# A change to a kernel

A Trainium2 kernel in raw Bass. Each change is traced through the code before it is run; then its result is given, and at the end why.

## The inputs

From the reference program:

~~~python
kernel_name = 'mk_hybrid_d1_jaxref_r8_b79f65'
~~~

The reference program's inputs, by name, type and shape:

~~~text
L0_attn_a_x: float32 [1, 2048, 128]
L0_attn_a_Wq: float32 [128, 128]
L0_attn_a_Wk: float32 [128, 128]
L0_attn_a_Wv: float32 [128, 128]
L0_attn_a_Wo: float32 [128, 128]
L0_attn_b_Wq: float32 [256, 128]
L0_attn_b_Wkv_down: float32 [64, 128]
L0_attn_b_Wk_up: float32 [256, 64]
L0_attn_b_Wv_up: float32 [256, 64]
L0_attn_b_Wo: float32 [128, 256]
L0_ffn_wi_w: float32 [512, 128]
L0_ffn_wo_w: float32 [128, 512]
L0_ffn_lora_As: float32 [8, 16, 128]
L0_ffn_lora_Bs: float32 [8, 512, 16]
L0_ffn_top_k_indices: int32 [2]
L0_ffn_top_k_values: float32 [2]
~~~

## The kernel

This version passes the check below. Lines that stand in the diff are not repeated here, as marked.

~~~python
import numpy as np
import concourse.bass as bass
from concourse import mybir
from contextlib import ExitStack
def build(nc, x_in, a_wqT, a_wkT, a_wv, a_woT, b_wqT, b_wdT, b_wkT, b_wvT, b_woT,
          wiT, woT, lora_a, lora_bT, top_idx, top_val, row_expert, out):
    f32, f16, i32 = mybir.dt.float32, mybir.dt.float16, mybir.dt.int32
    ALU, ACT, AX = mybir.AluOpType, mybir.ActivationFunctionType, mybir.AxisListType.X
    ds = bass.ds
    P = 128
    N, D = x_in.shape
    TT = N // P
    BK = 512
    TB = BK // P
    NB = TT // TB
    EPS = 1e-5
# ... lines 17 to 22 stand in the diff
    NCH = N // QC
    QT = QC // P
# ... lines 25 to 33 stand in the diff
    E2 = 2
    ER = lora_a.shape[0]
    ctx = ExitStack()
    with ctx:
        def sb(name, shape, dt=f32):
            return ctx.enter_context(nc.sbuf_tensor(name, shape, dt))
        def sem(name):
            return ctx.enter_context(nc.semaphore(name))
        x = sb("x", [P, TT, D])
        awq, awk, awv, awo = (sb(n, [P, D]) for n in ("awq", "awk", "awv", "awo"))
        bwq, bwd, bwk = sb("bwq", [P, H * HD]), sb("bwd", [P, LR]), sb("bwk", [LR, H * HD])
        bwv, bwo = sb("bwv", [LR, H * HD]), sb("bwo", [P, HG, D])
        wi, wo = sb("wi", [P, F]), sb("wo", [P, FT, D])
        la, lb = sb("la", [ER, D]), sb("lb", [ER, F])
        idx_i, rowx = sb("idx_i", [ER, E2], i32), sb("rowx", [ER, 1])
        tv = sb("tv", [P, E2])
        ident, zero16 = sb("ident", [P, P]), sb("zero16", [P, BK], f16)
        ones = sb("ones", [P, HD])
        idx_f, pick = sb("idx_f", [ER, E2]), sb("pick", [ER, E2])
        lbx = sb("lbx", [ER, E2, F])
# ... lines 54 to 59 stand in the diff
        cmat, t1, zs = sb("cmat", [P, D]), sb("t1", [P, D]), sb("zs", [P, D])
        zmax, zsum, zrec = sb("zmax", [P, 1]), sb("zsum", [P, 1]), sb("zrec", [P, 1])
        ze, zn = sb("ze", [P, D]), sb("zn", [P, D])
        ntm, mix = sb("ntm", [P, D]), sb("mix", [P, D])
        r0, r1 = sb("r0", [P, 2, BK]), sb("r1", [P, 2, BK])
# ... lines 65 to 123 stand in the diff
            for b in range(NB):
                sp.wait_ge(s_xf, NB + b + 2)
                sp.dma_start(nat(out)[:, b * TB:(b + 1) * TB, :], x[:, b * TB:(b + 1) * TB, :]).then_inc(s_out, 16)
            sp.wait_ge(s_out, 16 * NB)
        @block.gpsimd
        def _(gp):
            gp.memset(ident[:, :], 0.0).then_inc(s_gp, 1)
            gp.wait_ge(s_gp, 1)
            gp.affine_select(out=ident[:, :], in_=ident[:, :], compare_op=ALU.not_equal, fill=1.0,
                             base=0, pattern=[[-1, P]], channel_multiplier=1).then_inc(s_const, 1)
            gp.memset(ones[:, :], 1.0).then_inc(s_const, 1)
            gp.memset(zero16[:, :], 0.0).then_inc(s_const, 1)
            gp.wait_ge(s_const, 3)
            gp.memset(Ks[SK:SR, :, :], 1.0).then_inc(s_ones, 1)
            gp.wait_ge(s_ones, 1)
            gp.wait_ge(s_az, 3)
            blocks = zs[:, :].rearrange("p (b j) -> p b j", j=AD)
            gp.affine_select(out=blocks, in_=blocks, compare_op=ALU.is_ge, fill=-1e30, base=0,
                             pattern=[[-AD, A_HEADS], [0, AD]], channel_multiplier=1).then_inc(s_gp, 1)
# ... lines 143 to 158 stand in the diff
        def _(act):
            for dst, src in ((la, lora_a), (lb, lora_bT), (wi, wiT)):
                act.dma_start(dst[:, :], src).then_inc(s_wf, 16)
            act.dma_start(wo[:, :, :], woT.rearrange("(t p) d -> p t d", p=P)).then_inc(s_wf, 16)
            act.dma_start(rowx[:, :], row_expert).then_inc(s_wf, 16)
            act.dma_start(idx_i[:, :], top_idx.partition_broadcast(ER)).then_inc(s_wf, 16)
            act.dma_start(tv[:, :], top_val.partition_broadcast(P)).then_inc(s_wf, 16)
# ... lines 166 to 174 stand in the diff
                    for ft in range(FT):
                        act.wait_ge(s_hid, c * FT + (k * NB * FT + ft + 1))
# ... lines 177 to 190 stand in the diff
            for n in range(2 * HG * NB):
                act.wait_ge(s_qk, n + 1)
                act.copy(high[:, n // NB, (n % NB) * BK:(n % NB + 1) * BK], ps[:, n % 4, :]).then_inc(s_hi, 1)
            for n in range(KB // 2):
# ... lines 195 to 220 stand in the diff
            chain = [0]
            def link(ins):
# ... lines 223 to 284 stand in the diff
            dve.wait_ge(s_ze, 1)
# ... lines 286 to 392 stand in the diff
                for t in range(b * TB, (b + 1) * TB):
                    last = mm(ps[:, b, (t % TB) * P:(t % TB + 1) * P], hT[:, t * P:(t + 1) * P], mix[:, :],
# ... lines 395 to 401 stand in the diff
            pe.wait_ge(s_xf, NB + 1)
            transposed(2)
            pe.wait_ge(s_hT, 3 * NB)
            pe.wait_ge(s_wb, 16 * 5)
            for b in range(NB):
# ... lines 407 to 414 stand in the diff
                   start=True, stop=True).then_inc(s_qk, 1)
            for n in range(KB // 2):
                if n >= 4:
                    pe.wait_ge(s_vc, n - 3)
                for k in range(2):
                    kb = 2 * n + k
                    last = mm(ps[:, 4 + n % 4, k * H * HD:(k + 1) * H * HD], latT[:, kb * P:(kb + 1) * P], bwv[:, :],
                              start=True, stop=True)
# ... lines 423 to 437 stand in the diff
                pe.transpose(ps[0:H * QT, MB0, 0:P], mcol[:, :], ident[:, :]).then_inc(s_mT, 1)
            def score_exp(chunk, p, u):
# ... lines 440 to 518 stand in the diff
    import concourse.bacc as bacc
    from concourse.bass_utils import run_bass_kernel_spmd
    a = {k: np.asarray(v) for k, v in inputs.items()}
    T = lambda v: np.ascontiguousarray(v.T)
    x = a["L0_attn_a_x"]
    experts, rank, d = a["L0_ffn_lora_As"].shape
    f = a["L0_ffn_lora_Bs"].shape[1]
    arrays = {
        "x_in": np.ascontiguousarray(x.reshape(-1, d)),
        "a_wqT": T(a["L0_attn_a_Wq"]), "a_wkT": T(a["L0_attn_a_Wk"]),
        "a_wv": np.ascontiguousarray(a["L0_attn_a_Wv"]), "a_woT": T(a["L0_attn_a_Wo"]),
        "b_wqT": T(a["L0_attn_b_Wq"]), "b_wdT": T(a["L0_attn_b_Wkv_down"]),
        "b_wkT": T(a["L0_attn_b_Wk_up"]), "b_wvT": T(a["L0_attn_b_Wv_up"]), "b_woT": T(a["L0_attn_b_Wo"]),
        "wiT": T(a["L0_ffn_wi_w"]), "woT": T(a["L0_ffn_wo_w"]),
        "lora_a": np.ascontiguousarray(a["L0_ffn_lora_As"].reshape(experts * rank, d)),
        "lora_bT": np.ascontiguousarray(a["L0_ffn_lora_Bs"].transpose(0, 2, 1).reshape(experts * rank, f)),
        "top_idx": np.ascontiguousarray(a["L0_ffn_top_k_indices"]),
        "top_val": np.ascontiguousarray(a["L0_ffn_top_k_values"]),
        "row_expert": np.repeat(np.arange(experts, dtype=np.float32), rank)[:, None],
    }
    nc = bacc.Bacc("TRN2", target_bir_lowering=False, num_devices=1)
    aps = [nc.dram_tensor(k, v.shape, mybir.dt.from_np(v.dtype), kind="ExternalInput").ap() for k, v in arrays.items()]
    out = nc.dram_tensor("out", arrays["x_in"].shape, mybir.dt.float32, kind="ExternalOutput").ap()
    build(nc, *aps, out)
    r = run_bass_kernel_spmd(nc, [arrays], core_ids=[0])
    return r.results[0]["out"].reshape(x.shape)
~~~

## The check

Each version is built for the chip and then run in the instruction-level simulator with its race detector on. The run must end, and the outputs must be finite and agree with the reference within bounds. A version can fail by a data race, a semaphore race, a deadlock, NaN or inf, wrong values, a read of memory that it has not written, or a refusal by the build. The simulator fills memory that was never written with NaN and refuses most reads of bytes that still belong to an earlier tile.

## Change 1, to the kernel above

~~~diff
--- before.py
+++ after.py
@@ -17,6 +17,7 @@
     A_HEADS = 16
     AD = D // A_HEADS
     H, HD, LR = 8, 32, b_wdT.shape[1]
+    HPG = 4
     HG = 2
     SCALE = float(HD) ** -0.5
     QC = 256
@@ -25,9 +26,10 @@
     KB = N // P
     KP = KB // 2
     SK = 3 * HD
-    MROW = 16 * 2 * QT
+    MROW = 16 * 2
     SR = SK + 2
     U = 8
+    SUM_SLOT = 5
     NM, NE = 2, 4
     F = wiT.shape[1]
     FT = F // P
@@ -54,6 +56,7 @@
         weff = sb("weff", [P, E2, F])
         stats, mean = sb("stats", [P, TT, 6]), sb("mean", [P, TT])
         std, rstd = sb("std", [P, TT]), sb("rstd", [P, TT])
+        diff, shift = sb("diff", [P, TT]), sb("shift", [P, TT])
         wide = sb("wide", [P, 2, N])
         h = wide[:, 0, :].rearrange("p (t d) -> p t d", d=D)
         hT = wide[:, 1, :]
@@ -65,59 +68,65 @@
         r = sb("r", [P, FT, BK])
         latT = sb("latT", [LR, N])
         high, low = sb("high", [P, 2 * HG, N], f16), sb("low", [P, 2 * HG, N], f16)
-        Qs, Ks = sb("Qs", [P, H, N], f16), sb("Ks", [P, H, N], f16)
+        Qs, Ks = sb("Qs", [P, NCH, H, QC], f16), sb("Ks", [P, H, N], f16)
         V = sb("V", [P, KB, H * HD])
         vst = sb("vst", [P, HG, 2, P])
         prob = high[:, :, :].bitcast(f32).rearrange("p s (h q) -> p (s h) q", q=QC).rearrange("p (k h) q -> p k h q", k=2)
         pair = low[:, 0:2, :].bitcast(f32).rearrange("p s (h q) -> p (s h) q", q=QC)
         mpart, mcol = sb("mpart", [P, H, U]), sb("mcol", [P, H * QT])
         mh, ml = sb("mh", [H * QT, P], f16), sb("ml", [H * QT, P], f16)
-        oraw, osum = sb("oraw", [P, BK]), sb("osum", [P, BK])
+        oraw, osum, orec = sb("oraw", [P, BK]), sb("osum", [P, BK]), sb("orec", [P, BK])
         oT = wide
         ps = ctx.enter_context(nc.psum_tensor("ps", [P, 8, BK], f32))
         MB0, EB0, OB, SB = 0, NM, NM + NE, NM + NE + 1
-        s_x, s_wa, s_wf, s_wb, s_out = (sem(n) for n in ("s_x", "s_wa", "s_wf", "s_wb", "s_out"))
-        s_gp, s_dv, s_ac = sem("s_gp"), sem("s_dv"), sem("s_ac")
+        s_in = [sem(f"s_in{b}") for b in range(NB)]
+        s_wa, s_wf, s_wb, s_out = (sem(n) for n in ("s_wa", "s_wf", "s_wb", "s_out"))
+        s_gp, s_dv, s_shift = sem("s_gp"), sem("s_dv"), sem("s_shift")
         s_const, s_pick, s_weffp, s_weff = sem("s_const"), sem("s_pick"), sem("s_weffp"), sem("s_weff")
-        NLN = 4
         s_st, s_ve = sem("s_st"), sem("s_ve")
         s_std, s_h, s_tr, s_hT = sem("s_std"), sem("s_h"), sem("s_tr"), sem("s_hT")
         s_ap, s_az, s_am = sem("s_ap"), sem("s_az"), sem("s_am")
         s_ze, s_mask = sem("s_ze"), sem("s_mask")
         s_mixp, s_x1 = sem("s_mixp"), sem("s_x1")
-        s_hid, s_r0, s_r1, s_r, s_y, s_xf = (sem(n) for n in ("s_hid", "s_r0", "s_r1", "s_r", "s_y", "s_xf"))
+        s_hid, s_r0, s_r1, s_r, s_dn, s_xf = (sem(n) for n in ("s_hid", "s_r0", "s_r1", "s_r", "s_dn", "s_xf"))
         s_lat, s_latc, s_qk, s_hi, s_lo, s_vp, s_vc = (sem(n) for n in ("s_lat", "s_latc", "s_qk", "s_hi", "s_lo", "s_vp", "s_vc"))
-        s_stack, s_ones = sem("s_stack"), sem("s_ones")
+        s_stack, s_lows, s_ones = [sem(f"s_stack{g}") for g in range(HG)], sem("s_lows"), sem("s_ones")
         s_sm, s_maxed, s_mcol, s_mT, s_mneg, s_mrow = (sem(n) for n in ("s_sm", "s_maxed", "s_mcol", "s_mT", "s_mneg", "s_mrow"))
         s_se, s_p, s_pv, s_pair, s_sum, s_vst = (sem(n) for n in ("s_se", "s_p", "s_pv", "s_pair", "s_sum", "s_vst"))
-        s_acc, s_evac, s_oT = sem("s_acc"), sem("s_evac"), sem("s_oT")
+        s_evac, s_orec, s_oT = sem("s_evac"), sem("s_orec"), sem("s_oT")
+        s_norm = sem("s_norm")
         s_wop, s_x3 = sem("s_wop"), sem("s_x3")
         block = ctx.enter_context(nc.Block())
+        K_HIGH, K_LOW, Q_HIGH, Q_LOW = (0, 2), 1, (0, 1), 2
+        def stack_of(n, row, hd):
+            rows = slice(row * HD, (row + 1) * HD)
+            return Qs[rows, :, hd, :] if n else Ks[rows, hd, :]
         nat = lambda t: t.rearrange("(t p) d -> p t d", p=P)
         @block.sync
         def _(sp):
             for b in range(NB):
-                sp.dma_start(x[:, b * TB:(b + 1) * TB, :], nat(x_in)[:, b * TB:(b + 1) * TB, :]).then_inc(s_x, 16)
+                sp.dma_start(x[:, b * TB:(b + 1) * TB, :], nat(x_in)[:, b * TB:(b + 1) * TB, :]).then_inc(s_in[b], 16)
             for dst, src in ((awk, a_wkT), (awq, a_wqT), (awv, a_wv), (awo, a_woT)):
                 sp.dma_start(dst[:, :], src).then_inc(s_wa, 16)
             for dst, src in ((bwq, b_wqT), (bwd, b_wdT), (bwk, b_wkT), (bwv, b_wvT)):
                 sp.dma_start(dst[:, :], src).then_inc(s_wb, 16)
             sp.dma_start(bwo[:, :, :], b_woT.rearrange("(g p) d -> p g d", p=P)).then_inc(s_wb, 16)
-            for n, (stack, parts) in enumerate(((Ks, (high, low, high)), (Qs, (high, high, low)))):
-                for g in range(HG):
-                    slot = n * HG + g
+            for g in range(HG):
+                for n, (stack, rows) in enumerate(((Ks, K_HIGH), (Qs, Q_HIGH))):
+                    slot = 2 * g + n
                     sp.wait_ge(s_hi, NB * (slot + 1))
-                    sp.wait_ge(s_lo, NB * (slot + 1))
-                    for hh in range(H // HG):
-                        for row, part in enumerate(parts):
-                            sp.dma_start(stack[row * HD:(row + 1) * HD, g * 4 + hh, :],
-                                         part[hh * HD:(hh + 1) * HD, slot, :]).then_inc(s_stack, 16)
+                    for hh in range(HPG):
+                        for row in rows:
+                            dst = stack_of(n, row, HPG * g + hh)
+                            src = high[hh * HD:(hh + 1) * HD, slot, :]
+                            if n:
+                                src = src.rearrange("r (c q) -> r c q", q=QC)
+                            sp.dma_start(dst, src).then_inc(s_stack[g], 16)
             def max_rows(chunk):
                 sp.wait_ge(s_mneg, 2 * chunk + 2)
                 for row, part in ((SK, mh), (SK + 1, ml)):
-                    for t in range(QT):
-                        sp.dma_start(Qs[row:row + 1, :, ds(chunk * QC + t * P, P)],
-                                     part[t * H:(t + 1) * H, :]).then_inc(s_mrow, 16)
+                    dst = Qs[row:row + 1, ds(chunk, 1), :, :].rearrange("o c h q -> o (c h q)")
+                    sp.dma_start(dst, part[:, :]).then_inc(s_mrow, 16)
             max_rows(0)
             with sp.Fori(0, NCH - 1) as c:
                 max_rows(c + 1)
@@ -143,16 +152,15 @@
             gp.wait_ge(s_gp, 2)
             gp.affine_select(out=blocks, in_=blocks, compare_op=ALU.is_ge, fill=-1e30, base=AD - 1,
                              pattern=[[AD, A_HEADS], [0, AD]], channel_multiplier=-1).then_inc(s_mask, 1)
-            gp.wait_ge(s_stack, 16 * 2 * H * 3)
+            gp.wait_ge(s_lows, 2 * HG)
             gp.sem_inc(s_pair, HG)
-            G4 = 4
             with gp.Fori(0, NCH) as c:
                 with gp.Fori(0, KP) as p:
                     n = c * KP + p
                     for g in range(HG):
                         gp.wait_ge(s_p, n * U + (NE + 4 * g + 4))
                         gp.wait_ge(s_sum, n * HG + (g + 1))
-                        hs = slice(g * G4, (g + 1) * G4)
+                        hs = slice(g * HPG, (g + 1) * HPG)
                         gp.tensor_tensor(pair[:, hs, :], prob[:, 0, hs, :], prob[:, 1, hs, :],
                                          ALU.add).then_inc(s_pair, 1)
         @block.scalar
@@ -166,9 +174,13 @@
             def ln(k):
                 act.wait_ge(s_ve, k + 1)
                 act.activation(std[:, :], std[:, :], ACT.Sqrt).then_inc(s_std, 1)
-            def transposed(k):
-                for b in range(0, NB, 2):
+                act.wait_ge(s_shift, k + 1)
+                for t in range(TT // 2, TT):
+                    act.activation(h[:, t, :], x[:, t, :], ACT.Identity, bias=shift[:, t:t + 1],
+                                   scale=rstd[:, t:t + 1]).then_inc(s_norm, 1)
+                for b in range(NB // 2, NB):
                     act.wait_ge(s_tr, NB * k + b + 1)
+                    act.wait_ge(s_hT, NB * k + b)
                     act.copy(hT[:, b * BK:(b + 1) * BK], ps[:, b, :]).then_inc(s_hT, 1)
             def ffn(k):
                 with act.Fori(0, NB) as c:
@@ -177,14 +189,11 @@
                         act.wait_ge(s_r, c * FT + (k * NB * FT + ft + 1))
                         act.activation(r0[:, ft % 2, :], ps[:, 2 * (ft % 2), :], ACT.Relu).then_inc(s_r0, 1)
             ln(0)
-            transposed(0)
             act.wait_ge(s_am, 1)
             act.activation(ze[:, :], zs[:, :], ACT.Exp, bias=zmax[:, :], accum_out=zsum[:, :]).then_inc(s_ze, 1)
             ln(1)
-            transposed(1)
             ffn(0)
             ln(2)
-            transposed(2)
             for b in range(NB):
                 act.wait_ge(s_lat, b + 1)
                 act.copy(latT[:, b * BK:(b + 1) * BK], ps[0:LR, 4 + b, :]).then_inc(s_latc, 1)
@@ -195,26 +204,37 @@
                 act.wait_ge(s_vp, n + 1)
                 act.copy(V[:, 2 * n:2 * n + 2, :].rearrange("p a b -> p (a b)"), ps[:, 4 + n % 4, :]).then_inc(s_vc, 1)
             act.sem_inc(s_p, NE)
-            with act.Fori(0, NCH) as c:
-                with act.Fori(0, KP) as p:
-                    n = c * KP + p
-                    for u in range(U):
-                        g, k, hp = u // 4, (u // 2) % 2, u % 2
-                        if u % 4 == 0:
-                            act.wait_ge(s_pair, n * HG + (g + 1))
-                        if u % 2 == 0:
-                            act.wait_ge(s_pv, n * 4 + (2 * g + k + 1))
-                        if u % 4 == 2:
-                            act.copy(vst[:, g, :, :], V[:, ds(p * 2, 2), g * P:(g + 1) * P]).then_inc(s_vst, 1)
-                        act.wait_ge(s_se, n * U + (u + 1))
-                        hs = slice(4 * g + 2 * hp, 4 * g + 2 * hp + 2)
-                        act.activation(prob[:, k, hs, :].rearrange("p a b -> p (a b)"), ps[:, EB0 + u % NE, :],
-                                       ACT.Exp, scale=SCALE).then_inc(s_p, 1)
-                act.wait_ge(s_acc, c + 1)
-                act.wait_ge(s_oT, c * HG + HG)
+            act.preload_act_table(ACT.Exp)
+            def exponentials(chunk, p, between=None):
+                n = chunk * KP + p
+                for u in range(U):
+                    g, k, hp = u // 4, (u // 2) % 2, u % 2
+                    if u % 4 == 0:
+                        act.wait_ge(s_pair, n * HG + (g + 1))
+                    if u % 2 == 0:
+                        act.wait_ge(s_pv, n * 4 + (2 * g + k + 1))
+                    if u % 4 == 2:
+                        act.copy(vst[:, g, :, :], V[:, ds(p * 2, 2), g * P:(g + 1) * P]).then_inc(s_vst, 1)
+                    act.wait_ge(s_se, n * U + (u + 1))
+                    hs = slice(HPG * g + 2 * hp, HPG * g + 2 * hp + 2)
+                    act.activation(prob[:, k, hs, :].rearrange("p a b -> p (a b)"), ps[:, EB0 + u % NE, :],
+                                   ACT.Exp, scale=SCALE).then_inc(s_p, 1)
+                    if between and u == SUM_SLOT:
+                        between()
+            def evacuate(chunk):
+                act.wait_ge(s_sum, chunk * HG * KP + (HG * KP + HG))
+                act.wait_ge(s_oT, chunk * HG + HG)
+                act.copy(osum[:, :], ps[:, SB, :]).then_inc(s_evac, 1)
                 act.copy(oraw[:, :], ps[:, OB, :]).then_inc(s_evac, 1)
+            exponentials(0, 0)
+            with act.Fori(0, NCH - 1) as c:
+                with act.Fori(1, KP) as p:
+                    exponentials(c, p)
+                exponentials(c + 1, 0, lambda: evacuate(c))
+            with act.Fori(1, KP) as p:
+                exponentials(NCH - 1, p)
+            evacuate(NCH - 1)
             ln(3)
-            transposed(3)
             ffn(1)
         @block.vector
         def _(dve):
@@ -223,62 +243,75 @@
                 chain[0] += 1
                 ins.then_inc(s_dv, 1)
                 dve.wait_ge(s_dv, chain[0])
+            def statistics(b):
+                for j in range(TB):
+                    t = ds(b * TB + j, 1)
+                    dve.bn_stats(stats[:, t, :], x[:, t, :]).then_inc(s_st, 1)
             def ln(k):
-                UN = 4
-                with dve.Fori(0, TT // UN) as q:
-                    for j in range(UN):
-                        dve.bn_stats(stats[:, ds(q * UN + j, 1), :], x[:, ds(q * UN + j, 1), :]).then_inc(s_st, 1)
                 dve.wait_ge(s_st, TT * (k + 1))
                 even, odd = stats[:, :, 1], stats[:, :, 4]
-                link(dve.tensor_tensor(mean[:, :], even, odd, ALU.add))
-                link(dve.tensor_tensor(std[:, :], even, odd, ALU.subtract))
-                link(dve.tensor_tensor(std[:, :], std[:, :], std[:, :], ALU.mult))
-                link(dve.scalar_tensor_tensor(std[:, :], std[:, :], D / 4.0, stats[:, :, 2], ALU.mult, ALU.add))
-                link(dve.tensor_tensor(std[:, :], std[:, :], stats[:, :, 5], ALU.add))
-                link(dve.tensor_scalar(mean[:, :], mean[:, :], 0.5, None, ALU.mult))
+                dve.tensor_tensor(mean[:, :], even, odd, ALU.add).then_inc(s_dv, 1)
+                dve.tensor_tensor(std[:, :], stats[:, :, 2], stats[:, :, 5], ALU.add).then_inc(s_dv, 1)
+                chain[0] += 2
+                link(dve.tensor_tensor(diff[:, :], even, odd, ALU.subtract))
+                dve.tensor_scalar(mean[:, :], mean[:, :], 0.5, None, ALU.mult).then_inc(s_dv, 1)
+                chain[0] += 1
+                link(dve.tensor_tensor(diff[:, :], diff[:, :], diff[:, :], ALU.mult))
+                link(dve.scalar_tensor_tensor(std[:, :], diff[:, :], D / 4.0, std[:, :], ALU.mult, ALU.add))
                 dve.tensor_scalar(std[:, :], std[:, :], 1.0 / D, EPS, ALU.mult, ALU.add).then_inc(s_ve, 1)
                 dve.wait_ge(s_std, k + 1)
                 link(dve.reciprocal(rstd[:, :], std[:, :]))
-                with dve.Fori(0, TT // UN) as q:
-                    for j in range(UN):
-                        t = ds(q * UN + j, 1)
-                        dve.tensor_scalar(h[:, t, :], x[:, t, :], mean[:, t], rstd[:, t],
-                                          ALU.subtract, ALU.mult).then_inc(s_h, 1)
-            def transposed(k):
-                for b in range(1, NB, 2):
+                dve.scalar_tensor_tensor(shift[:, :], mean[:, :], -1.0, rstd[:, :], ALU.mult, ALU.mult).then_inc(s_shift, 1)
+                for t in range(TT // 2):
+                    dve.tensor_scalar(h[:, t, :], x[:, t, :], mean[:, t:t + 1], rstd[:, t:t + 1],
+                                      ALU.subtract, ALU.mult).then_inc(s_h, 1)
+                for b in range(NB // 2):
                     dve.wait_ge(s_tr, NB * k + b + 1)
                     dve.tensor_copy(hT[:, b * BK:(b + 1) * BK], ps[:, b, :]).then_inc(s_hT, 1)
             def ffn(k):
-                with dve.Fori(0, NB) as c:
-                    for ft in range(FT):
-                        n = c * FT + (k * NB * FT + ft)
-                        dve.wait_ge(s_hid, n + 1)
-                        dve.tensor_scalar(r1[:, ft % 2, :], ps[:, 2 * (ft % 2) + 1, :], 0.0, tv[:, 1:2],
-                                          ALU.max, ALU.mult).then_inc(s_r1, 1)
-                        dve.wait_ge(s_r1, n + 1)
-                        dve.wait_ge(s_r0, n + 1)
-                        dve.wait_ge(s_y, c + (k * NB + 1))
-                        dve.scalar_tensor_tensor(r[:, ft, :], r0[:, ft % 2, :], tv[:, 0:1], r1[:, ft % 2, :],
-                                                 ALU.mult, ALU.add).then_inc(s_r, 1)
-                    dve.wait_ge(s_y, c + (k * NB + 2))
+                def mix_experts(c, ft):
+                    n = c * FT + (k * NB * FT + ft)
+                    dve.wait_ge(s_hid, n + 1)
+                    dve.tensor_scalar(r1[:, ft % 2, :], ps[:, 2 * (ft % 2) + 1, :], 0.0, tv[:, 1:2],
+                                      ALU.max, ALU.mult).then_inc(s_r1, 1)
+                    dve.wait_ge(s_r1, n + 1)
+                    dve.wait_ge(s_r0, n + 1)
+                    dve.wait_ge(s_dn, n + 1)
+                    dve.scalar_tensor_tensor(r[:, ft, :], r0[:, ft % 2, :], tv[:, 0:1], r1[:, ft % 2, :],
+                                             ALU.mult, ALU.add).then_inc(s_r, 1)
+                def add_result(c):
+                    dve.wait_ge(s_dn, c * FT + (k * NB * FT + 2 * FT))
                     xs = x[:, ds(c * TB, TB), :].rearrange("p a b -> p (a b)")
                     dve.tensor_tensor(xs, ps[:, 4, :], xs, ALU.add).then_inc(s_xf, 1)
+                    if k == 0:
+                        dve.wait_ge(s_xf, c + 2)
+                        statistics(c)
+                mix_experts(0, 0)
+                with dve.Fori(0, NB - 1) as c:
+                    for ft in range(1, FT):
+                        mix_experts(c, ft)
+                    mix_experts(c + 1, 0)
+                    add_result(c)
+                for ft in range(1, FT):
+                    mix_experts(NB - 1, ft)
+                add_result(NB - 1)
+            for b in range(NB):
+                dve.wait_ge(s_in[b], 16)
+                statistics(b)
+            ln(0)
             dve.wait_ge(s_wf, 16 * 7)
             link(dve.tensor_copy(idx_f[:, :], idx_i[:, :]))
             link(dve.tensor_scalar(pick[:, :], idx_f[:, :], rowx[:, 0:1], None, ALU.is_equal))
             for e in range(E2):
                 dve.tensor_scalar(lbx[:, e, :], lb[:, :], pick[:, e:e + 1], None, ALU.mult).then_inc(s_pick, 1)
-            for e in range(E2):
-                dve.wait_ge(s_weffp, e + 1)
-                dve.tensor_tensor(weff[:, e, :], ps[:, 6 + e, :], wi[:, :], ALU.add).then_inc(s_weff, 1)
-            dve.wait_ge(s_x, 16 * NB)
-            ln(0)
-            transposed(0)
             for n, dst in enumerate((cmat, t1)):
                 dve.wait_ge(s_ap, n + 1)
                 dve.tensor_copy(dst[:, :], ps[:, 4 + n, 0:D]).then_inc(s_az, 1)
             dve.wait_ge(s_ap, 3)
-            dve.tensor_scalar(zs[:, :], ps[:, 6, 0:D], float(AD) ** -0.5, None, ALU.mult).then_inc(s_az, 1)
+            dve.tensor_scalar(zs[:, :], ps[:, 4, 0:D], float(AD) ** -0.5, None, ALU.mult).then_inc(s_az, 1)
+            for e in range(E2):
+                dve.wait_ge(s_weffp, e + 1)
+                dve.tensor_tensor(weff[:, e, :], ps[:, 6 + e, :], wi[:, :], ALU.add).then_inc(s_weff, 1)
             dve.wait_ge(s_mask, 1)
             link(dve.reduce_max(zrec[:, :], zs[:, :], axis=AX))
             dve.tensor_scalar(zmax[:, :], zrec[:, :], -1.0, None, ALU.mult).then_inc(s_am, 1)
@@ -286,107 +319,161 @@
             dve.wait_ge(s_am, 1)
             link(dve.reciprocal(zrec[:, :], zsum[:, :]))
             dve.tensor_scalar(zn[:, :], ze[:, :], zrec[:, 0:1], None, ALU.mult).then_inc(s_az, 1)
-            for n, dst in enumerate((ntm, mix)):
+            for n, (dst, bank) in enumerate(((ntm, 5), (mix, 4))):
                 dve.wait_ge(s_ap, n + 4)
-                dve.tensor_copy(dst[:, :], ps[:, 4 + n, 0:D]).then_inc(s_az, 1)
+                dve.tensor_copy(dst[:, :], ps[:, bank, 0:D]).then_inc(s_az, 1)
             for b in range(NB):
                 dve.wait_ge(s_mixp, b + 1)
                 xs = x[:, b * TB:(b + 1) * TB, :].rearrange("p a b -> p (a b)")
                 dve.tensor_tensor(xs, ps[:, b, :], xs, ALU.add).then_inc(s_x1, 1)
-            dve.wait_ge(s_x1, NB)
+                dve.wait_ge(s_x1, b + 1)
+                statistics(b)
             dve.sem_inc(s_r, 2)
             ln(1)
-            transposed(1)
             ffn(0)
-            dve.wait_ge(s_xf, NB + 1)
             ln(2)
-            transposed(2)
             for n in range(2 * HG * NB):
                 cols = slice((n % NB) * BK, (n % NB + 1) * BK)
                 dve.wait_ge(s_hi, n + 1)
                 dve.tensor_tensor(low[:, n // NB, cols], ps[:, n % 4, :], high[:, n // NB, cols],
                                   ALU.subtract).then_inc(s_lo, 1)
+                if n % NB == NB - 1:
+                    slot = n // NB
+                    g, of_q = slot // 2, slot % 2
+                    dve.wait_ge(s_lo, n + 1)
+                    for hh in range(HPG):
+                        dst = stack_of(of_q, Q_LOW if of_q else K_LOW, HPG * g + hh)
+                        src = low[hh * HD:(hh + 1) * HD, slot, :]
+                        if of_q:
+                            src = src.rearrange("r (c q) -> r c q", q=QC)
+                        last = dve.tensor_copy(dst, src)
+                    last.then_inc(s_lows, 1)
             dve.sem_inc(s_maxed, NM)
             dve.sem_inc(s_oT, HG)
-            def maxima(chunk):
-                with dve.Fori(0, H) as hd:
-                    for u in range(U):
-                        dve.wait_ge(s_sm, chunk * H * U + (hd * U + (u + 1)))
-                        dve.reduce_max(mpart[:, ds(hd, 1), u:u + 1], ps[:, MB0 + u % NM, :], axis=AX).then_inc(s_maxed, 1)
+            def maxima(chunk, hd, units=range(U)):
+                for u in units:
+                    dve.wait_ge(s_sm, chunk * H * U + (hd * U + (u + 1)))
+                    dve.reduce_max(mpart[:, ds(hd, 1), u:u + 1], ps[:, MB0 + u % NM, :], axis=AX).then_inc(s_maxed, 1)
+            def columns(chunk):
                 dve.wait_ge(s_maxed, chunk * H * U + (H * U + NM))
-                dve.reduce_max(mcol[:, :].rearrange("p (t h) -> p t h", t=QT),
-                               mpart[:, :, :].rearrange("p h (t j) -> p t h j", t=QT),
+                dve.reduce_max(mcol[:, :], mpart[:, :, :].rearrange("p h (t j) -> p (h t) j", t=QT),
                                axis=AX).then_inc(s_mcol, 1)
+            def split(chunk):
                 dve.wait_ge(s_mT, chunk + 1)
                 dve.wait_ge(s_mrow, chunk * MROW)
                 mT = ps[0:H * QT, MB0, 0:P]
                 dve.tensor_scalar(mh[:, :], mT, -1.0, None, ALU.mult).then_inc(s_mneg, 1)
                 dve.wait_ge(s_mneg, chunk * 2 + 1)
                 dve.scalar_tensor_tensor(ml[:, :], mT, -1.0, mh[:, :], ALU.mult, ALU.subtract).then_inc(s_mneg, 1)
-            def evacuate(chunk):
-                dve.wait_ge(s_acc, chunk + 1)
-                dve.wait_ge(s_oT, chunk * HG + HG)
-                dve.reciprocal(osum[:, :], ps[:, SB, :]).then_inc(s_evac, 1)
+            RP = BK // U
+            def reciprocals(chunk, piece):
+                dve.wait_ge(s_evac, chunk * 2 + 3)
+                dve.reciprocal(orec[:, ds(piece * RP, RP)], osum[:, ds(piece * RP, RP)]).then_inc(s_orec, 1)
+            def normalise(chunk):
                 dve.wait_ge(s_evac, chunk * 2 + 4)
+                dve.wait_ge(s_orec, chunk * U + U)
                 for g in range(HG):
                     dve.tensor_tensor(oT[:, g, ds(chunk * QC, QC)], oraw[:, g * QC:(g + 1) * QC],
-                                      osum[:, g * QC:(g + 1) * QC], ALU.mult).then_inc(s_oT, 1)
-            maxima(0)
-            with dve.Fori(0, NCH - 1) as c:
-                maxima(c + 1)
-                evacuate(c)
-            evacuate(NCH - 1)
+                                      orec[:, g * QC:(g + 1) * QC], ALU.mult).then_inc(s_oT, 1)
+            def with_maxima(c, of_last):
+                with dve.Fori(2, H) as hd:
+                    maxima(c + 1, hd)
+                    if of_last:
+                        reciprocals(c - 1, hd - 2)
+                columns(c + 1)
+                maxima(c + 2, 0, range(0, 2))
+                split(c + 1)
+                maxima(c + 2, 0, range(2, U))
+                if of_last:
+                    reciprocals(c - 1, H - 2)
+                    reciprocals(c - 1, H - 1)
+                    normalise(c - 1)
+                maxima(c + 2, 1)
+            with dve.Fori(0, H) as hd:
+                maxima(0, hd)
+            columns(0)
+            maxima(1, 0, range(0, 2))
+            split(0)
+            maxima(1, 0, range(2, U))
+            maxima(1, 1)
+            with_maxima(0, False)
+            with dve.Fori(1, NCH - 1) as c:
+                with_maxima(c, True)
+            for chunk in (NCH - 2, NCH - 1):
+                for piece in range(U):
+                    reciprocals(chunk, piece)
+                normalise(chunk)
             for b in range(NB):
                 dve.wait_ge(s_wop, b + 1)
                 xs = x[:, b * TB:(b + 1) * TB, :].rearrange("p a b -> p (a b)")
                 dve.tensor_tensor(xs, ps[:, b, :], xs, ALU.add).then_inc(s_x3, 1)
-            dve.wait_ge(s_x3, NB)
+                dve.wait_ge(s_x3, b + 1)
+                statistics(b)
             ln(3)
-            transposed(3)
             ffn(1)
         @block.tensor
         def _(pe):
             mm = pe.matmul
-            def transposed(k):
+            def transposed(k, then=None):
                 for b in range(NB):
-                    pe.wait_ge(s_h, TT * k + (b + 1) * TB)
+                    half = NB // 2
+                    if b < half:
+                        pe.wait_ge(s_h, TT // 2 * k + (b + 1) * TB)
+                    else:
+                        pe.wait_ge(s_norm, TT // 2 * k + (b - half + 1) * TB)
                     for t in range(TB):
                         last = pe.transpose(ps[:, b, t * P:(t + 1) * P], h[:, b * TB + t, :], ident[:, :])
                     last.then_inc(s_tr, 1)
+                    if then:
+                        then(b)
             def ffn(k):
-                pe.wait_ge(s_hT, NB * (k * 2 + 2))
-                with pe.Fori(0, NB) as c:
-                    for ft in range(FT):
-                        pe.wait_ge(s_r, c * FT + (k * NB * FT + ft + 1))
-                        for e in range(E2):
-                            last = mm(ps[:, 2 * (ft % 2) + e, :], weff[:, e, ft * P:(ft + 1) * P],
-                                      hT[:, ds(c * BK, BK)], start=True, stop=True)
-                        last.then_inc(s_hid, 1)
-                    pe.wait_ge(s_r, c * FT + (k * NB * FT + FT + 2))
-                    pe.wait_ge(s_xf, c + (k * NB + 1))
+                def hidden(c, ft):
+                    pe.wait_ge(s_hT, c + (k * 2 * NB + NB + 1))
+                    pe.wait_ge(s_r, c * FT + (k * NB * FT + ft + 1))
+                    for e in range(E2):
+                        last = mm(ps[:, 2 * (ft % 2) + e, :], weff[:, e, ft * P:(ft + 1) * P],
+                                  hT[:, ds(c * BK, BK)], start=True, stop=True)
+                    last.then_inc(s_hid, 1)
+                def down(c, ft):
+                    pe.wait_ge(s_r, c * FT + (k * NB * FT + ft + 3))
+                    if ft == 0:
+                        pe.wait_ge(s_xf, c + (k * NB + 1))
                     for t in range(TB):
-                        for ft in range(FT):
-                            last = mm(ps[:, 4, t * P:(t + 1) * P], r[:, ft, t * P:(t + 1) * P], wo[:, ft, :],
-                                      start=(ft == 0), stop=(ft == FT - 1))
-                    last.then_inc(s_y, 1)
+                        last = mm(ps[:, 4, t * P:(t + 1) * P], r[:, ft, t * P:(t + 1) * P], wo[:, ft, :],
+                                  start=(ft == 0 and t == 0), stop=(ft == FT - 1), skip_group_check=True)
+                    last.then_inc(s_dn, 1)
+                def chunk(c, more):
+                    for ft in range(1, FT):
+                        hidden(c, ft)
+                        down(c, ft - 1)
+                    if more:
+                        hidden(c + 1, 0)
+                    down(c, FT - 1)
+                hidden(0, 0)
+                with pe.Fori(0, NB - 1) as c:
+                    chunk(c, True)
+                chunk(NB - 1, False)
             pe.wait_ge(s_const, 3)
-            for e in range(E2):
+            def lora(e):
                 pe.wait_ge(s_pick, e + 1)
                 mm(ps[:, 6 + e, :], la[:, :], lbx[:, e, :], start=True, stop=True).then_inc(s_weffp, 1)
-            transposed(0)
+            def gram(b):
+                for t in range(b * TB, (b + 1) * TB):
+                    last = mm(ps[:, 4, 0:D], h[:, t, :], h[:, t, :], start=(t == 0), stop=(t == TT - 1))
+                if b == NB - 1:
+                    last.then_inc(s_ap, 1)
+            transposed(0, gram)
             pe.wait_ge(s_wa, 64)
-            for t in range(TT):
-                last = mm(ps[:, 4, 0:D], h[:, t, :], h[:, t, :], start=(t == 0), stop=(t == TT - 1))
-            last.then_inc(s_ap, 1)
             pe.wait_ge(s_az, 1)
             mm(ps[:, 5, 0:D], cmat[:, :], awk[:, :], start=True, stop=True).then_inc(s_ap, 1)
+            lora(0)
             pe.wait_ge(s_az, 2)
-            pe.wait_ge(s_weff, E2)
-            mm(ps[:, 6, 0:D], t1[:, :], awq[:, :], start=True, stop=True).then_inc(s_ap, 1)
+            mm(ps[:, 4, 0:D], t1[:, :], awq[:, :], start=True, stop=True).then_inc(s_ap, 1)
+            lora(1)
             pe.wait_ge(s_az, 4)
-            mm(ps[:, 4, 0:D], zn[:, :], awv[:, :], start=True, stop=True).then_inc(s_ap, 1)
+            mm(ps[:, 5, 0:D], zn[:, :], awv[:, :], start=True, stop=True).then_inc(s_ap, 1)
             pe.wait_ge(s_az, 5)
-            mm(ps[:, 5, 0:D], ntm[:, :], awo[:, :], start=True, stop=True).then_inc(s_ap, 1)
+            mm(ps[:, 4, 0:D], ntm[:, :], awo[:, :], start=True, stop=True).then_inc(s_ap, 1)
             pe.wait_ge(s_az, 6)
             pe.wait_ge(s_hT, NB)
             for b in range(NB):
@@ -395,7 +482,8 @@
                               start=True, stop=True)
                 last.then_inc(s_mixp, 1)
             pe.wait_ge(s_x1, NB)
-            pe.sem_inc(s_y, 1)
+            pe.sem_inc(s_dn, FT)
+            pe.wait_ge(s_weff, E2)
             pe.sem_inc(s_xf, 1)
             transposed(1)
             ffn(0)
@@ -407,8 +495,9 @@
                 mm(ps[0:LR, 4 + b, :], bwd[:, :], hT[:, b * BK:(b + 1) * BK], start=True, stop=True).then_inc(s_lat, 1)
             pe.wait_ge(s_latc, NB)
             for n in range(2 * HG * NB):
-                g, b = (n // NB) % HG, n % NB
-                w, rhs = (bwk, latT) if n < HG * NB else (bwq, hT)
+                slot, b = n // NB, n % NB
+                g, of_q = slot // 2, slot % 2
+                w, rhs = (bwq, hT) if of_q else (bwk, latT)
                 if n >= 4:
                     pe.wait_ge(s_lo, n - 3)
                 mm(ps[:, n % 4, :], w[:, g * P:(g + 1) * P], rhs[:, b * BK:(b + 1) * BK],
@@ -423,15 +512,14 @@
                 last.then_inc(s_vp, 1)
             pe.wait_ge(s_vc, KB // 2)
             pe.wait_ge(s_lo, 2 * HG * NB)
-            pe.wait_ge(s_ones, 1)
-            pe.wait_ge(s_stack, 16 * 2 * H * 3)
             pe.sem_inc(s_pv, 4)
             pe.sem_inc(s_sum, HG)
-            pe.sem_inc(s_evac, 0 + 2)
+            pe.sem_inc(s_evac, 2)
             def score_max(chunk, hd, u):
                 t, j = u // 4, u % 4
                 pe.wait_ge(s_maxed, chunk * H * U + (hd * U + (u + 1)))
-                mm(ps[:, MB0 + u % NM, :], Qs[0:SK, ds(hd, 1), ds(chunk * QC + t * P, P)],
+                at = chunk if isinstance(chunk, int) else chunk % NCH
+                mm(ps[:, MB0 + u % NM, :], Qs[0:SK, ds(at, 1), ds(hd, 1), t * P:(t + 1) * P],
                    Ks[0:SK, ds(hd, 1), j * BK:(j + 1) * BK], start=True, stop=True).then_inc(s_sm, 1)
             def max_transpose(chunk):
                 pe.wait_ge(s_mcol, chunk + 1)
@@ -440,79 +528,98 @@
                 g, k, hp = u // 4, (u // 2) % 2, u % 2
                 pe.wait_ge(s_p, (chunk * KP + p) * U + (u + 1))
                 for a in range(2):
-                    hd = 4 * g + 2 * hp + a
+                    hd = HPG * g + 2 * hp + a
                     last = mm(ps[:, EB0 + u % NE, a * QC:(a + 1) * QC], Ks[0:SR, hd, ds(p * 2 * P + k * P, P)],
-                              Qs[0:SR, hd, ds(chunk * QC, QC)], start=True, stop=True)
+                              Qs[0:SR, ds(chunk, 1), hd, :], start=True, stop=True)
                 last.then_inc(s_se, 1)
             def weigh(n, g, k):
                 if k == 0:
                     pe.wait_ge(s_vst, n * HG + (g + 1))
                 pe.wait_ge(s_p, n * U + (NE + 4 * g + 2 * k + 2))
-                for j in range(4):
+                for j in range(HPG):
                     last = mm(ps[j * HD:(j + 1) * HD, OB, g * QC:(g + 1) * QC], vst[:, g, k, j * HD:(j + 1) * HD],
-                              prob[:, k, 4 * g + j, :], start=False, stop=True, skip_group_check=True)
+                              prob[:, k, HPG * g + j, :], start=False, stop=True, skip_group_check=True)
                 last.then_inc(s_pv, 1)
             def total(n, g):
                 pe.wait_ge(s_pair, n * HG + (HG + g + 1))
-                for j in range(4):
-                    last = mm(ps[j * HD:(j + 1) * HD, SB, g * QC:(g + 1) * QC], ones[:, :], pair[:, 4 * g + j, :],
+                for j in range(HPG):
+                    last = mm(ps[j * HD:(j + 1) * HD, SB, g * QC:(g + 1) * QC], ones[:, :], pair[:, HPG * g + j, :],
                               start=False, stop=True, skip_group_check=True)
                 last.then_inc(s_sum, 1)
-            def attend(c, with_max):
-                pe.wait_ge(s_evac, c * 2 + 2)
+            def clear(chunk):
+                pe.wait_ge(s_evac, chunk * 2 + 2)
                 for bank in (OB, SB):
                     mm(ps[:, bank, :], zero16[:, 0:P], zero16[:, :], start=True, stop=True)
-                pe.wait_ge(s_mrow, c * MROW + MROW)
-                def iteration(p, first):
-                    n = c * KP + p
+            def first(chunk, head_of, rest):
+                n = chunk * KP
+                pe.wait_ge(s_mrow, chunk * MROW + MROW)
+                for u in range(U):
+                    score_max(*head_of, u)
+                    score_exp(chunk, 0, u)
+                    if rest and u == 1:
+                        weigh(n - 1, 1, 1)
+                    if rest and u == 2:
+                        total(n - 1, 0)
+                    if rest and u == SUM_SLOT:
+                        total(n - 1, 1)
+                clear(chunk)
+                for g, k in ((0, 0), (0, 1), (1, 0)):
+                    weigh(n, g, k)
+            def pair_of_blocks(chunk, p, head_of=None, transpose=False):
+                n = chunk * KP + p
+                units = list(range(U))
+                for u in range(U):
+                    if transpose and u == 2:
+                        max_transpose(chunk + 1)
+                    elif head_of:
+                        if transpose and u == 3:
+                            pe.wait_ge(s_mneg, chunk * 2 + 4)
+                        score_max(*head_of, units.pop(0))
+                    score_exp(chunk, p, u)
+                    if u == 1:
+                        weigh(n - 1, 1, 1)
+                    if u == 2:
+                        total(n - 1, 0)
+                    if u == 3:
+                        weigh(n, 0, 0)
+                    if u == 5:
+                        weigh(n, 0, 1)
+                    if u == 6:
+                        total(n - 1, 1)
+                    if u == 7:
+                        weigh(n, 1, 0)
+                    if transpose and u == 6:
+                        score_max(*head_of, units.pop(0))
+            for g in range(HG):
+                pe.wait_ge(s_stack[g], 16 * 4 * HPG)
+                pe.wait_ge(s_lows, 2 * (g + 1))
+                with pe.Fori(g * HPG, (g + 1) * HPG) as hd:
                     for u in range(U):
-                        if with_max:
-                            score_max(c + 1, p, u)
-                        score_exp(c, p, u)
-                        if u == 1 and not first:
-                            weigh(n - 1, 1, 1)
-                        if u == 2 and not first:
-                            total(n - 1, 0)
-                        if u == 3:
-                            weigh(n, 0, 0)
-                        if u == 5:
-                            weigh(n, 0, 1)
-                        if u == 6 and not first:
-                            total(n - 1, 1)
-                        if u == 7:
-                            weigh(n, 1, 0)
-                iteration(0, True)
-                with pe.Fori(1, KP) as p:
-                    iteration(p, False)
-                n = c * KP + (KP - 1)
-                weigh(n, 1, 1)
-                total(n, 0)
-                pe.wait_ge(s_pair, n * HG + (HG + 2))
-                for j in range(4):
-                    last = mm(ps[j * HD:(j + 1) * HD, SB, QC:2 * QC], ones[:, :], pair[:, 4 + j, :],
-                              start=False, stop=True, skip_group_check=True)
-                last.then_inc(s_sum, 1)
-            def finish_chunk():
-                mm(ps[:, SB, 0:2], zero16[:, 0:P], zero16[:, 0:2], start=False, stop=True,
-                   skip_group_check=True).then_inc(s_acc, 1)
-            with pe.Fori(0, H) as hd:
-                for u in range(U):
-                    score_max(0, hd, u)
-            max_transpose(0)
+                        score_max(0, hd, u)
+            for u in range(U):
+                if u == 2:
+                    max_transpose(0)
+                    pe.wait_ge(s_mneg, 2)
+                score_max(1, 0, u)
+            first(0, (1, 1), False)
             with pe.Fori(0, NCH - 1) as c:
-                attend(c, True)
-                finish_chunk()
-                max_transpose(c + 1)
-            attend(NCH - 1, False)
-            finish_chunk()
-            pe.wait_ge(s_oT, HG * (NCH + 1))
-            for b in range(NB):
+                with pe.Fori(1, KP - 1) as p:
+                    pair_of_blocks(c, p, (c + 1, p + 1))
+                pair_of_blocks(c, KP - 1, (c + 2, 0), True)
+                first(c + 1, (c + 2, 1), True)
+            with pe.Fori(1, KP) as p:
+                pair_of_blocks(NCH - 1, p)
+            n = NCH * KP
+            weigh(n - 1, 1, 1)
+            total(n - 1, 0)
+            total(n - 1, 1)
+            for b in range(NB):
+                pe.wait_ge(s_oT, HG * ((b + 1) * BK // QC + 1))
                 for t in range(b * TB, (b + 1) * TB):
                     for g in range(HG):
                         last = mm(ps[:, b, (t % TB) * P:(t % TB + 1) * P], oT[:, g, t * P:(t + 1) * P], bwo[:, g, :],
                                   start=(g == 0), stop=(g == HG - 1))
                 last.then_inc(s_wop, 1)
-            pe.wait_ge(s_x3, NB)
             transposed(3)
             ffn(1)
 def kernel(**inputs):
~~~

### Trace

1. Inventory, in diff order.
- Constants: MROW 32, HPG, SUM_SLOT.
- New `diff`, `shift`, `orec`. Qs becomes [P, NCH, H, QC].
- Semaphores: `s_in[b]`, `s_stack[g]`, `s_lows`, `s_shift`, `s_norm`, `s_orec`, `s_dn`.
- Sync: only high parts go by DMA, slots interleaved K/Q, and the maximum rows go in one DMA each.
- GpSimd waits `s_lows`, not `s_stack`.
- Scalar: half of the normalisation and of the hT copies, `exponentials`, `evacuate`.
- Vector: statistics fused into the residual adds, low copies, split maxima, piecewise reciprocals.
- Tensor: split FFN `hidden`/`down`, gram interleaved, banks 4 and 5 swapped, attention software-pipelined across chunks, some waits removed.

2. Sizes. NB=4 fits `ps[:, 4 + b, :]`, so N=2048, TT=16, TB=4, NCH=8, QT=2, KB=16, KP=8, H=8. Qs keeps 8*8*256 = 16384 f16 per partition, as before. New tiles are `diff` and `shift` (16 fp32 each) and `orec` (2 KiB), which is small growth.

3. Do the stacks hold the right parts? K rows are high, low, high and Q rows high, high, low, matching `K_HIGH, K_LOW, Q_HIGH, Q_LOW = (0, 2), 1, (0, 1), 2`. The PE uses `slot = n // NB`, `g = slot // 2`, `of_q = slot % 2`, and sync uses `2 * g + n`: the same mapping. DMAs per g: 2*4*2 = 16, so 256 = `16 * 4 * HPG`. The low copies move 32 partitions between 32-aligned starts. Vector is strict FIFO, and `s_lows` reaches 2 for g=0 and 4 for g=1. Counts agree.

4. `prob` aliases `high`. Could Scalar overwrite it while the stack DMAs read? The first Exp waits `s_se`, which the PE raises only after `pe.wait_ge(s_stack[g], ...)` for both g. `pair` aliases `low`, and GpSimd waits `s_lows` 4. Both are ordered.

5. Removed `pe.wait_ge(s_ones, 1)`: who orders the ones rows in Ks? GpSimd itself waits `s_ones` before the masks. Vector then waits `s_mask`, and the PE waits `s_az` 4, so the memset is ordered by that chain.

6. Maximum rows. mcol is now (h t), its transpose has row h*2+t, and the flattened Qs row is (h, t*128+j): 16*128 = 2048 elements. Two DMAs per chunk give 32 = MROW. `split(chunk)` waits `s_mrow` at chunk*32 before rewriting mh and ml. The data agree.

7. FFN. `s_dn` is preset to 4 if FT=4, in general FT. `mix_experts` at n waits n+1, so the down step n-FT has read r[:, ft]. `down` for index m waits `s_r` m+3, with preset 2. Bank 4 gets one start for the whole bank: it clears the bits, so the first write at each t overwrites. `add_result(c)` waits FT + (c+1)*FT. These close.

8. Attention prologue: banks 0 and 1 carry the maxima, and `max_transpose` also writes bank 0: `pe.transpose(ps[0:H * QT, MB0, 0:P], ...)`. Its only wait is `pe.wait_ge(s_mcol, chunk + 1)`; the function is fully visible across diff and listing.
The PE issues, in order:
- `score_max(1, 0, 0)`: waits `s_maxed` 65 (preset 2, so 63 maxima), writes bank 0.
- `score_max(1, 0, 1)`: waits 66, writes bank 1.
- `max_transpose(0)`: waits `s_mcol` 1, writes bank 0.

Vector issues `columns(0)` (raises `s_mcol` to 1), then `maxima(1, 0, range(0, 2))`, whose first reduce waits `s_sm` 65 and reads all of bank 0, then `split(0)`.

9. Is the unit-0 reduce ordered before the transpose? It would have to complete before an increment on which the PE waits. That reduce raises `s_maxed` to 67. The PE's last `s_maxed` wait before the transpose is 66, and `s_mcol` 1 comes from the instruction before the reduce. The next such wait, `score_max(1, 0, 2)` at 67, stands after the transpose. Nor does the transpose precede the reduce by any wait: Vector waits `s_mT` only in `split(0)`. So the PE write to bank 0, partitions 0..15, columns 0..127 and Vector's read of the same bytes are unordered. `s_mcol` releases the PE at about the moment when Vector proceeds straight from `columns` to the reduce. The Trainium skill's PSUM page says a TensorE write and a VectorE read on one bank and quadrant at once are a collision, with no arbitration.

10. Does the steady loop repeat it? In `pair_of_blocks(c, KP - 1, (c + 2, 0), True)`, u=0 writes bank 0 and u=1 writes bank 1. At u=2 comes `max_transpose(c + 1)`, waiting `s_mcol` c+2. In `with_maxima`, `columns(c + 1)` again precedes `maxima(c + 2, 0, range(0, 2))`. The intervening `score_exp` waits concern `s_p` from Scalar, not these reduces. Same gap for c = 0, 3 and 6.

11. Counts of the pipelined heads: pairs 1..6 send heads 2..7 of c+1, pair 7 sends head 0 of c+2, and `first` sends head 1. Vector consumes the same sequence. At c=6 the chunk is 8, reduced by `chunk % NCH` to 0, so the read is in bounds. No deadlock shows here.

12. The tail. The output projection writes bank 0 for b=0 after `s_oT` 6, i.e. after chunk 1 is normalised. The surplus `maxima(8, 1)` still reads banks 0 and 1, after `normalise(5)`. The last clear waits evacuation of chunk 6, which depends on `normalise(5)` only, so no printed wait orders units 6 and 7 of that surplus head before the bank 0 and 1 writes. In time the reduces likely finish far earlier, but it is a second unordered pair.

13. Removed `pe.wait_ge(s_x3, NB)`: `transposed(3)` waits `s_h` 28, which Vector raises after all four adds. Ordered.

14. Weighing. The first fault met is the bank 0 transpose against the unit-0 reduce in the prologue, independent of schedule as a missing order. Damaged maxima could shift the softmax offset, yet the race detector should report first. The forecast is a data race.

Verdict before the run: it fails with a data race (chance of passing: 5 in 100).

### Result

The version failed with a data race.

~~~text
PsumBankConflict: PSUM bank conflict (core 0): PE WRITE(ps) and the earlier DVE READ(ps) both use PSUM bank 1, partitions 0-31, and nothing orders them: the earlier instruction is DVE instruction #89 and engine PE is only synchronized with DVE instructions through #88.
Prior Instruction I-803 : DVE TensorCopy wait:S[s_tr]>=6 out=[dt.float32@wide_set+2560:[[4096, 128], [1, 512]]] in=[dt.float32@ps_set+512:[[4096, 128], [1, 512]]]  update:S[s_hT]++1
Current Instruction I-1776 :  PE Matmult out=[dt.float32@ps_set+512:[[4096, 128], [1, 512]]] in=[dt.float32@wide_set+2048:[[4096, 128], [1, 512]], dt.float32@weff_set+512:[[1024, 128], [1, 128]]] start_tensor_calc=True stop_tensor_calc=True tile_size=(128, 128) tile_position=(0, 0)  update:S[s_hid]++1
~~~

## Trying a fix

PE's matmul writes bank 1 while DVE #89, the hT copy waiting `s_tr` 6 (`k` = 1, `b` = 1), may still read it; PE has synchronised only through #88. `hidden(0, 0)` of `ffn(0)` waits `s_hT` 0 + 4 + 1 = 5, one copy, but `e = 1` writes bank 1. The former wait was 8. The new wait counts hT columns and forgets the transpose banks; `hidden(0, 1)` likewise overruns Scalar's copies from banks 2 and 3. Two copies must precede `hidden(0, 0)` and all four the loop; a larger offset inside `hidden` would deadlock at late `c`. The same missing bank release stands in steps 9, 10 and 12: `max_transpose` needs 64 + 1 + 2 on `s_maxed`, and the projection needs 512 + 16 + 2.

~~~diff
--- before.py
+++ after.py
@@ -429,5 +429,4 @@
             def ffn(k):
                 def hidden(c, ft):
-                    pe.wait_ge(s_hT, c + (k * 2 * NB + NB + 1))
                     pe.wait_ge(s_r, c * FT + (k * NB * FT + ft + 1))
                     for e in range(E2):
@@ -450,5 +449,7 @@
                         hidden(c + 1, 0)
                     down(c, FT - 1)
+                pe.wait_ge(s_hT, k * 2 * NB + NB + 2)
                 hidden(0, 0)
+                pe.wait_ge(s_hT, k * 2 * NB + 2 * NB)
                 with pe.Fori(0, NB - 1) as c:
                     chunk(c, True)
@@ -524,4 +525,5 @@
             def max_transpose(chunk):
                 pe.wait_ge(s_mcol, chunk + 1)
+                pe.wait_ge(s_maxed, chunk * H * U + (H * U + NM + 1))
                 pe.transpose(ps[0:H * QT, MB0, 0:P], mcol[:, :], ident[:, :]).then_inc(s_mT, 1)
             def score_exp(chunk, p, u):
@@ -614,4 +616,5 @@
             total(n - 1, 0)
             total(n - 1, 1)
+            pe.wait_ge(s_maxed, NCH * H * U + 2 * U + NM)
             for b in range(NB):
                 pe.wait_ge(s_oT, HG * ((b + 1) * BK // QC + 1))
~~~

Counts 6 and 8 release banks 0 and 1, then 2 and 3, before the first FFN writes; `ffn(1)` gets 14 and 16. The `s_maxed` waits name reduces that Vector issues without needing the PE work behind them, so no cycle should arise; the final total is 528 reduces plus the preset 2. The main risk is another unordered access in the long attention pipeline that the early failure hid, such as reuse of `mpart`. Chance of passing: 77 in 100.

The patched version failed with a data race.

~~~text
RaceCondition: Single-core race (core 0)
WRITE(mpart) without proper synchronization with prior op READ(mpart) which is DVE instruction #257, but this WRITE is only synchronized with DVE instructions through #256.
Prior Instruction I-1096 : DVE TensorReduce wait:S[s_maxed]>=66 out=[dt.float32@mcol_set:[[16, 128], [1, 16]]] in=[dt.float32@mpart_set:[[64, 128], [4, 16], [1, 4]]] op=AluOpType.max axis=AxisListType.X  update:S[s_mcol]++1
Current Instruction I-1098 : DVE TensorReduce wait:S[s_sm]>=65 out=[dt.float32@mpart_set:[[64, 128], [1, 1]]] in=[dt.float32@ps_set:[[4096, 128], [1, 512]]] op=AluOpType.max axis=AxisListType.X  update:S[s_maxed]++1
~~~

### A second try, on top of the first

The first cause held: the bank 1 conflict is gone, and a second fault that it hid shows. DVE #257 is `reduce_max` in `columns(0)`, which waits `s_maxed` 66 and reads all of `mpart`. The next reduce, of `maxima(1, 0, range(0, 2))`, waits `s_sm` 65 and writes an `mpart` cell. That count comes from `score_max(1, 0, 0)`, which waits `s_maxed` 65, an increment from before #257, so the writer knows DVE only through #256. Formerly `split` stood between the reads and the next writes and waited `s_mT`, which implied `s_mcol`; the change moved two maxima ahead of `split`. Vector must observe its own `s_mcol` first. A wait of `chunk + 1` at the end of `columns` covers the prologue and every `with_maxima` call.

~~~diff
--- before.py
+++ after.py
@@ -359,4 +359,5 @@
                 dve.reduce_max(mcol[:, :], mpart[:, :, :].rearrange("p h (t j) -> p (h t) j", t=QT),
                                axis=AX).then_inc(s_mcol, 1)
+                dve.wait_ge(s_mcol, chunk + 1)
             def split(chunk):
                 dve.wait_ge(s_mT, chunk + 1)
~~~

Each `columns` raises `s_mcol` by one, so the wait is met by the reduce just issued and cannot deadlock; every later `mpart` write then follows the read. Reuse of `orec` is already ordered through `s_oT` and `s_evac`, and `mh` and `ml` through `s_mrow`. The remaining risk lies in the steady loop, the tail and `ffn(1)`, which the run may not have reached, though their counts close by recount. Chance of passing: 80 in 100.

The patched version passed the check.

The run confirms the build and the whole simulated run; the patched version was not run on a chip. The patch cures the reported faults. It gives up part of the early start: the loop waits for all four `hT` copies, which banks 2 and 3 require. The two `s_maxed` waits were not tested alone. "Vector must observe its own `s_mcol` first" is too strong: a second `mpart` buffer would also do.

## Why change 1 failed

The Trainium skill's PSUM page decides the first fault: a TensorE write and a VectorE read of one bank and quadrant must be ordered, as hardware does not arbitrate. The single wait for all copies gave that order before. On hardware the page gives a collision error and wrong data on overlap; that timing was not run. For `mpart`, the race detector wants a same-engine write ordered after an earlier read; `split` ordered it before. No run here shows whether a chip would go wrong at that pair.

The trace in hindsight. The forecast of a data race was right, but the reported pair is not the one it named: it lies in `ffn(0)`, before attention. Step 7 decided the miss. It ends "These close" after checking `s_dn`, `s_r` and bank 4, but never sets the relaxed `s_hT` wait against the banks that `hidden` writes. Step 14's "The first fault met is the bank 0 transpose" is false.

The race of steps 8 to 10 was not reported in any run, but the count holds: PE had waited for 66 and the reduce gives 67, for which the patched version waits. Step 12's pair also stands; the patched version waits for 8*8*8+2*8+2 = 530. Steps 8 and 9 set the moved reduces against the PE alone, and so missed the `mpart` cells that `columns` may still be reading.

To carry over. When a whole-phase wait is relaxed to a per-block wait so that the next phase starts early, list the PSUM banks the next phase writes and check that the new count, or another wait, covers the reader of each one, not only the block of input data it needs. When work is moved ahead of a wait, check also which reuse of a buffer that wait had ordered, on the same engine too.
